# Group index scatters and their index reload queued at routing time and issued in small batches over later loop trips

A Trainium2 kernel in raw Bass, reviewed for correctness before it was run.

## The reference

~~~python
import numpy as np
import jax
import jax.numpy as jnp
def _softmax(x, axis=-1):
    return jax.nn.softmax(x, axis=axis)
def _gelu(x):
    return jax.nn.gelu(x, approximate=True)
def _silu(x):
    return jax.nn.silu(x)
def _sigmoid(x):
    return jax.nn.sigmoid(x)
def _layernorm(x, axis=-1, eps=1e-05):
    m = jnp.mean(x, axis=axis, keepdims=True)
    v = jnp.var(x, axis=axis, keepdims=True)
    return (x - m) / jnp.sqrt(v + eps)
def _scatter_add(tgt, idx, src, axis=0):
    return tgt.at[idx].add(src)
def _segment_sum(src, seg, n):
    return jax.ops.segment_sum(src, seg, n)
kernel_name = 'mk_seq_preln_d1_jaxref_r2_728c2d'
def setup_inputs(seed: int=0):
    np.random.seed(seed)
    _w = jnp.asarray
    def _L0_attn_setup():
        import jax, jax.numpy as jnp
        import numpy as np
        FP32_EPS = 1.1920929e-07
        def rms_norm(x):
            return x * jax.lax.rsqrt(jnp.mean(x * x, axis=-1, keepdims=True) + FP32_EPS)
        key = jax.random.key(seed)
        k1, k2, k3, k4 = jax.random.split(key, 4)
        n_embd, n_qkv = (512, 512)
        B, T = (4, 4096)
        def casted_init(k, out_f, in_f):
            s = 3.0 ** 0.5 * in_f ** (-0.5)
            return jax.random.uniform(k, (out_f, in_f), jnp.float32, -s, s)
        return {'x': jax.random.normal(k1, (B, T, n_embd), jnp.float32), 'w_qkv': casted_init(k2, 3 * n_qkv, n_embd), 'w_swiglu': casted_init(k3, 2 * n_embd, n_qkv), 'w_out': casted_init(k4, n_embd, n_embd)}
    _L0_attn_in = _L0_attn_setup()
    def _L0_ffn_setup():
        import jax, jax.numpy as jnp
        import numpy as np
        E = 8
        K = 2
        B, S, H = (4, 1024, 512)
        key = jax.random.key(seed)
        k1, k2, k3 = jax.random.split(key, 3)
        hidden_states = jax.random.normal(k1, (B, S, H), dtype=jnp.float32)
        weight = jax.random.normal(k2, (E, H, H), dtype=jnp.float32) * 0.02
        bias = jnp.zeros((E, H), dtype=jnp.float32)
        router_weight = jax.random.normal(k3, (E, H), dtype=jnp.float32) * 0.01
        router_bias = jnp.zeros((E,), dtype=jnp.float32)
        return {'hidden_states': hidden_states, 'weight': weight, 'bias': bias, 'router_weight': router_weight, 'router_bias': router_bias}
    _L0_ffn_in = _L0_ffn_setup()
    _d = {'L0_attn_x': _L0_attn_in['x'], 'L0_attn_w_qkv': _L0_attn_in['w_qkv'], 'L0_attn_w_swiglu': _L0_attn_in['w_swiglu'], 'L0_attn_w_out': _L0_attn_in['w_out'], 'L0_ffn_weight': _L0_ffn_in['weight'], 'L0_ffn_bias': _L0_ffn_in['bias'], 'L0_ffn_router_weight': _L0_ffn_in['router_weight'], 'L0_ffn_router_bias': _L0_ffn_in['router_bias']}
    _x0 = _d['L0_attn_x']
    _d['L0_attn_x'] = jax.random.normal(jax.random.fold_in(jax.random.key(seed), 1), (8, 1024, 512), dtype=_x0.dtype)
    del _x0
    return _d
def reference(L0_attn_x, L0_attn_w_qkv, L0_attn_w_swiglu, L0_attn_w_out, L0_ffn_weight, L0_ffn_bias, L0_ffn_router_weight, L0_ffn_router_bias):
    def _L0_attn_ref(x, w_qkv, w_swiglu, w_out):
        import jax, jax.numpy as jnp
        import numpy as np
        FP32_EPS = 1.1920929e-07
        def rms_norm(x):
            return x * jax.lax.rsqrt(jnp.mean(x * x, axis=-1, keepdims=True) + FP32_EPS)
        qkv = jnp.einsum('btd,ed->bte', rms_norm(x), w_qkv)
        q, k, v = jnp.split(qkv, 3, axis=-1)
        q = rms_norm(q)
        k = rms_norm(k)
        w = jnp.exp(k)
        kv = w * v
        w = jnp.cumsum(w, axis=1)
        kv = jnp.cumsum(kv, axis=1)
        y = kv / (w + 1e-06)
        y = jax.nn.sigmoid(q) * y
        uv = jnp.einsum('bte,fe->btf', y, w_swiglu)
        u, g = jnp.split(uv, 2, axis=-1)
        return x + jnp.einsum('btd,ed->bte', u * jax.nn.silu(g), w_out)
    def _L0_ffn_ref(hidden_states, weight, bias, router_weight, router_bias):
        import jax, jax.numpy as jnp
        import numpy as np
        E = 8
        K = 2
        B, S, H = (4, 1024, 512)
        b, s, h = hidden_states.shape
        flat = hidden_states.reshape(b * s, h)
        logits = flat @ router_weight.T + router_bias
        scores = jax.nn.softmax(logits, axis=-1)
        _, topk_idx = jax.lax.top_k(scores, K)
        y = jnp.einsum('th,ehk->tek', flat, weight) + bias[None]
        sel = jnp.take_along_axis(y, topk_idx[:, :, None], axis=1)
        out = sel.sum(axis=1).reshape(b, s, h)
        return out
    x = L0_attn_x
    x = x + _L0_attn_ref(_layernorm(x, axis=-1), L0_attn_w_qkv, L0_attn_w_swiglu, L0_attn_w_out)
    x = x + _L0_ffn_ref(_layernorm(x, axis=-1), L0_ffn_weight, L0_ffn_bias, L0_ffn_router_weight, L0_ffn_router_bias)
    return x
_drawn_inputs = setup_inputs
def setup_inputs(seed=0):
    import zlib
    import numpy as np
    out = dict(_drawn_inputs(seed))
    spreads = {'L0_ffn_bias': (0.0, 0.1), 'L0_ffn_router_bias': (0.0, 0.1)}
    factors = {'L0_attn_w_qkv': 2.906}
    for name, (base, spread) in spreads.items():
        noise = np.random.default_rng([zlib.crc32(name.encode()), seed]).standard_normal(out[name].shape)
        drawn = base * np.exp(spread * noise) if base else spread * noise
        out[name] = jnp.asarray(drawn.astype(out[name].dtype))
    for name, factor in factors.items():
        out[name] = (out[name] * factor).astype(out[name].dtype)
    return out
~~~

## The kernel before

This version passed the check below.

~~~python
import numpy as np
import concourse.bass as bass
from concourse import mybir
from contextlib import ExitStack
T = 64
H = 512
E = 8
GROUPS = [29, 23, 12]
LN_EPS = 1e-05
RMS_EPS = 1.1920929e-07
Q1 = 1.0 + RMS_EPS
Q0 = LN_EPS * RMS_EPS
MAGIC = 12582912.0
HALF = 0.5 - 1.0 / 256.0
def build_program(nc, x, wq, wk, wv, wu, wg, wo, wm, bm, wr, br, consts, out):
    f32, f32r = mybir.dt.float32, mybir.dt.float32r
    bf16, u32, i32 = mybir.dt.bfloat16, mybir.dt.uint32, mybir.dt.int32
    ALU = mybir.AluOpType
    ACT = mybir.ActivationFunctionType
    AX = mybir.AxisListType
    NG = len(GROUPS)
    G0 = [sum(GROUPS[:g]) for g in range(NG)]
    NTS = [2 * n + E - 1 for n in GROUPS]
    J0 = [sum(NTS[:g]) for g in range(NG)]
    NJ = sum(NTS)
    group_of = [g for g in range(NG) for _ in range(GROUPS[g])]
    tile_group = [g for g in range(NG) for _ in range(NTS[g])]
    xd = x.rearrange("b (t p) h -> (b t) p h", p=128)
    od = out.rearrange("b (t p) h -> (b t) p h", p=128)
    wmv = wm.rearrange("e (k p) n -> e p k n", p=128)
    slots = [wk, wv, wq, wg, wu, wo]
    x1d = nc.dram_tensor("x1_scratch", [T * 128, H], f32).ap()
    x1v = x1d.rearrange("(t p) h -> t p h", p=128)
    x2d = [nc.dram_tensor(f"x2_scratch{g}", [GROUPS[g] * 128, H], f32).ap() for g in range(NG)]
    ysd = [nc.dram_tensor(f"y_scratch{g}", [NTS[g] * 128, H], f32).ap() for g in range(NG)]
    ixd = [nc.dram_tensor(f"index_scratch{g}", [NTS[g] * 128, 1], i32).ap() for g in range(NG)]
    ctx = ExitStack()
    with ctx:
        def sb(name, shape, dt=f32):
            return ctx.enter_context(nc.sbuf_tensor(name, shape, dt))
        def sem(name):
            return ctx.enter_context(nc.semaphore(name))
        R = sb("R", [128, E * 4096], f32r)
        F = sb("F", [128, 6 * 512], f32r)
        B = sb("B", [128, 29 * 512])
        def blk(n, m=1):
            return B[:, n * 512:(n + m) * 512]
        Rf, Ff = R[:, :].bitcast(f32), F[:, :].bitcast(f32)
        X = [blk(0), blk(1), blk(2)]
        XS, WT, KVT, EQT, DD = blk(3), blk(4), blk(5), blk(6), blk(7)
        CW, CKV, TH_, S1 = blk(8), blk(9), blk(10), blk(11)
        XX = [blk(12 + n) for n in range(4)]
        X1 = [blk(16), blk(17)]
        X2 = [blk(18), blk(19)]
        X2T = blk(20)
        ST = [blk(21, 4), blk(25, 4)]
        BB = blk(0, 8)
        XG = [blk(8 + n) for n in range(4)]
        YO = [blk(21 + n) for n in range(3)]
        CX = [blk(24 + n) for n in range(3)]
        CA = [blk(12 + n) for n in range(3)]
        CB = [blk(15 + n) for n in range(3)]
        def fr(n):
            return F[:, n * 512:(n + 1) * 512], Ff[:, n * 512:(n + 1) * 512]
        def w3(slot, part, k, lo=0, n=512):
            at = slot * 4096 + part * 2048 + k * 512 + lo
            return R[:, at:at + n]
        junk = sb("junk", [128, 512], bf16)
        ident = sb("ident", [128, 128])
        ones = sb("ones", [128, 128])
        wrs = sb("wrs", [128, 4, E])
        brs = sb("brs", [128, E])
        revf = sb("revf", [128, E])
        seg = sb("seg", [128, E, max(GROUPS)], bf16)
        zt = sb("zt", [128, max(NTS)], i32)
        tok = sb("tok", [128, max(GROUPS)], i32)
        trib = sb("trib", [128, 128], bf16)
        oneb = sb("oneb", [128, 128], bf16)
        eoff = sb("eoff", [128, max(NTS)])
        mh = sb("mh", [128, 2])
        NSR = 8
        mv = sb("mv", [128, NSR, 2])
        nm = sb("nm", [128, NSR])
        pa = sb("pa", [128, NSR, 2])
        pr = sb("pr", [128, NSR, 2])
        r1 = sb("r1", [128, NSR])
        ss = sb("ss", [128, NSR, 2])
        sa = sb("sa", [128, NSR, 2])
        sr = sb("sr", [128, NSR, 2])
        nq = sb("nq", [128, NSR])
        mv2 = sb("mv2", [128, NSR, 2])
        nm2 = sb("nm2", [128, NSR])
        a2 = sb("a2", [128, NSR])
        pr2 = sb("pr2", [128, NSR])
        bst = sb("bst", [128, 6])
        bst2 = sb("bst2", [128, 6])
        L = sb("L", [128, E, T])
        pos = sb("pos", [128, 2, T], u32)
        pot = sb("pot", [128, 2, T], u32)
        idx = sb("idx", [128, NJ], u32)
        etw = sb("etw", [128, NJ], i32)
        etb = sb("etb", [128, NJ], i32)
        names = ["pK", "pV", "pQ", "pG", "pU", "pO", "pX", "pH"]
        pK, pV, pQ, pG, pU, pO, pX, pH = [
            ctx.enter_context(nc.psum_tensor(n, [128, 512], f32)) for n in names]
        done = {}
        plans = {"V": [], "A": [], "P": [], "E": [], "S": []}
        esem = {k: sem(f"s_{k}") for k in plans}
        count = {k: 0 for k in plans}
        seen = {k: {} for k in plans}
        def add(q, label, i, waits, fn):
            count[q] += 1
            done[label, i] = (esem[q], count[q])
            plans[q].append((waits, fn, esem[q], 1))
        dsem = {}
        def dma(q, label, i, ring, waits, fn, n=1):
            key = (label, i % ring)
            s, c = dsem.get(key, (None, 0))
            if s is None:
                s = sem(f"d_{label}_{i % ring}")
            c += 16 * n
            dsem[key] = (s, c)
            done[label, i] = (s, c)
            plans[q].append((waits, fn, s, 16))
        def play(q, e):
            for waits, fn, s, step in plans[q]:
                for label, i in waits:
                    if i < 0:
                        continue
                    ws, v = done[label, i]
                    if seen[q].get(id(ws), 0) < v:
                        seen[q][id(ws)] = v
                        e.wait_ge(ws, v)
                r = fn(e)
                for ins in (r if isinstance(r, list) else [r]):
                    ins.then_inc(s, step)
        chainsem = sem("s_chain")
        chain = [0]
        def link(e, ins):
            chain[0] += 1
            ins.then_inc(chainsem, 1)
            e.wait_ge(chainsem, chain[0])
        v, a, p, pe = nc.vector, nc.scalar, nc.gpsimd, nc.tensor
        cons = [(ident[:, :], consts["ident"]), (trib[:, :], consts["tri"]), (oneb[:, :], consts["oneb"]),
                (revf[:, :], consts["rev"]), (seg[:, :, :], consts["seg"]), (tok[:, :], consts["tok"]),
                (eoff[:, :], consts["jrow"]),
                (wrs[:, :, :], wr.rearrange("(k p) e -> p k e", p=128)),
                (brs[:, :], br.rearrange("(a e) -> a e", a=1).broadcast_to([128, E]))]
        def load_x(i):
            dma("S", "x", i, 3, [("xs", i - 3), ("xx", i - 3), ("stat", i - 3)],
                lambda e: e.dma_start(X[i % 3], xd[i]))
        def load_w(c, src):
            dma("S", "w", c, 2, [("whi", c - 2), ("wlo", c - 2)],
                lambda e: e.dma_start(ST[c % 2].rearrange("p (k n) -> p k n", k=4), src))
        def split_w(c, slot, waits):
            add("A", "whi", c, [("w", c)] + waits,
                lambda e: a.activation(R[:, slot * 4096:slot * 4096 + 2048], ST[c % 2], ACT.Copy))
            add("V", "wlo", c, [("w", c), ("whi", c)] + waits,
                lambda e: v.tensor_tensor(R[:, slot * 4096 + 2048:slot * 4096 + 4096], ST[c % 2],
                                          Rf[:, slot * 4096:slot * 4096 + 2048], ALU.subtract))
        for c in range(1):
            load_x(c)
        dma("S", "const", 0, 1, [], lambda e: [e.dma_start(o, i_) for o, i_ in cons[:1]], 1)
        load_w(0, slots[0].rearrange("(k p) n -> p k n", p=128))
        load_w(1, slots[1].rearrange("(k p) n -> p k n", p=128))
        load_x(1)
        for c in range(2, 6):
            load_w(c, slots[c].rearrange("(k p) n -> p k n", p=128))
        load_x(2)
        dma("S", "const", 1, 2, [], lambda e: [e.dma_start(o, i_) for o, i_ in cons[1:]], len(cons) - 1)
        load_w(6, wmv[6])
        load_w(7, wmv[7])
        add("V", "mh", 0, [], lambda e: v.memset(mh[:, :], -0.5))
        add("V", "ones", 0, [], lambda e: v.memset(ones[:, :], 1.0))
        add("V", "zt", 0, [], lambda e: v.memset(zt[:, :], 0))
        for g in range(NG):
            dma("S", "ix0", g, NG, [("zt", 0)],
                lambda e, g=g: e.dma_start(ixd[g].rearrange("(p j) o -> p (j o)", p=128), zt[:, 0:NTS[g]]))
        def stat(i):
            r = i % NSR
            def f(e):
                link(e, v.bn_stats(bst[:, :], X[i % 3]))
                link(e, v.bn_aggr(mv[:, r, :], bst[:, :]))
                v.tensor_scalar(nm[:, r:r + 1], mv[:, r, 0:1], -1.0, None, ALU.mult)
                v.tensor_scalar(pa[:, r, 0:1], mv[:, r, 1:2], LN_EPS, None, ALU.add)
                return v.tensor_scalar(pa[:, r, 1:2], mv[:, r, 1:2], Q1, Q0, ALU.mult, ALU.add)
            add("V", "stat", i, [("x", i), ("xs", i - NSR), ("xx", i - NSR)], f)
        def pool_x(i):
            r = i % NSR
            add("P", "pr", i, [("stat", i), ("mh", 0)],
                lambda e: p.tensor_tensor(pr[:, r, :], pa[:, r, :], mh[:, :], ALU.pow))
            add("P", "r1", i, [("pr", i)],
                lambda e: p.tensor_scalar(r1[:, r:r + 1], pr[:, r, 0:1], 1.0, None, ALU.add))
            add("P", "xs", i, [("pr", i), ("x", i), ("XT", i - 1)],
                lambda e: p.tensor_scalar(XS, X[i % 3], nm[:, r:r + 1], pr[:, r, 1:2], ALU.add, ALU.mult))
            add("P", "xx", i, [("r1", i), ("x1", i - 4)],
                lambda e: p.tensor_scalar(XX[i % 4], X[i % 3], nm[:, r:r + 1], r1[:, r:r + 1], ALU.add, ALU.mult))
        def transposes(dst, src):
            for k in range(4):
                ins = pe.transpose(dst[:, k * 128:(k + 1) * 128], src[:, k * 128:(k + 1) * 128], ident[:, :])
            return ins
        def pe_x(i):
            add("E", "XT", i, [("const", 0), ("xs", i), ("xl", i - 1), ("lg", i - 5)],
                lambda e: transposes(pX, XS))
        def xh(i):
            add("A", "xh", i, [("XT", i), ("Qm", i - 1)], lambda e: a.activation(fr(0)[0], pX[:, :], ACT.Copy))
        def xl(i):
            add("V", "xl", i, [("xh", i), ("Qm", i - 1)],
                lambda e: v.tensor_tensor(fr(1)[0], pX[:, :], fr(0)[1], ALU.subtract))
        def token_mm(bank, slot, hi, lo):
            for k in range(4):
                th, tl = hi[:, k * 128:(k + 1) * 128], lo[:, k * 128:(k + 1) * 128]
                pe.matmul(bank[:, :], th, w3(slot, 0, k), start=(k == 0), stop=False)
                pe.matmul(bank[:, :], th, w3(slot, 1, k), start=False, stop=False)
                ins = pe.matmul(bank[:, :], tl, w3(slot, 0, k), start=False, stop=(k == 3))
            return ins
        def qkv(i):
            for label, bank, slot, free in (("Km", pK, 0, "scw"), ("Vm", pV, 1, "sckv"), ("Qm", pQ, 2, "den")):
                add("E", label, i, [("xh", i), ("xl", i), (free, i - 1), ("whi", slot), ("wlo", slot)],
                    lambda e, bank=bank, slot=slot: token_mm(bank, slot, fr(0)[0], fr(1)[0]))
        def sq(i, j):
            r = i % NSR
            add("A", f"sq{j}", i, [("Km" if j == 0 else "Qm", i), (f"ra{j}", i - NSR)],
                lambda e: a.activation(junk[:, :], (pK if j == 0 else pQ)[:, :], ACT.Square,
                                       accum_out=ss[:, r, j:j + 1]))
        def rms(i, j):
            r = i % NSR
            add("P", f"ra{j}", i, [(f"sq{j}", i)],
                lambda e: p.tensor_scalar(sa[:, r, j:j + 1], ss[:, r, j:j + 1], 1.0 / H, RMS_EPS, ALU.mult, ALU.add))
            add("P", f"rr{j}", i, [(f"ra{j}", i), ("expk", i - NSR), ("mh", 0)],
                lambda e: p.tensor_tensor(sr[:, r, j:j + 1], sa[:, r, j:j + 1], mh[:, 0:1], ALU.pow))
            if j:
                add("P", "nq", i, [("rr1", i), ("expq", i - NSR)],
                    lambda e: p.tensor_scalar(nq[:, r:r + 1], sr[:, r, 1:2], -1.0, None, ALU.mult))
        def expk(i):
            r = i % NSR
            add("A", "expk", i, [("rr0", i), ("TW", i - 1), ("kv", i - 1)],
                lambda e: a.activation(WT, pK[:, :], ACT.Exp, scale=sr[:, r, 0:1]))
        def expq(i):
            r = i % NSR
            add("A", "expq", i, [("nq", i), ("TQ", i - 1)],
                lambda e: a.activation(EQT, pQ[:, :], ACT.Exp, scale=nq[:, r:r + 1]))
        def kv(i):
            add("V", "kv", i, [("expk", i), ("Vm", i), ("TKV", i - 1)],
                lambda e: v.tensor_tensor(KVT, WT, pV[:, :], ALU.mult))
        def tr(i):
            add("E", "TW", i, [("expk", i)], lambda e: transposes(pK, WT))
            add("E", "TKV", i, [("kv", i)], lambda e: transposes(pV, KVT))
            add("E", "TQ", i, [("expq", i)], lambda e: transposes(pQ, EQT))
        def scan(i):
            for label, t_, bank, buf, init, war in (("scw", "TW", pK, CW, 1e-06, "den"), ("sckv", "TKV", pV, CKV, 0.0, "y")):
                def f(e, bank=bank, buf=buf, init=init):
                    for k in range(4):
                        first = init if i % 8 == 0 else buf[:, k * 128 + 127:k * 128 + 128]
                        ins = v.tensor_tensor_scan(buf[:, k * 128:(k + 1) * 128], ones[:, :],
                                                   bank[:, k * 128:(k + 1) * 128], first, ALU.mult, ALU.add)
                    return ins
                add("V", label, i, [(t_, i), ("ones", 0), (label, i - 1), (war, i - 1)], f)
        def y_chain(i):
            add("V", "den", i, [("TQ", i), ("scw", i), ("yl", i - 1), ("yh", i - 1)],
                lambda e: v.scalar_tensor_tensor(out=DD, in0=pQ[:, :], scalar=1.0, in1=CW, op0=ALU.add, op1=ALU.mult))
            add("V", "rec", i, [("den", i)], lambda e: v.reciprocal(DD, DD))
            add("V", "y", i, [("rec", i), ("sckv", i)], lambda e: v.tensor_tensor(DD, DD, CKV, ALU.mult))
        def yh(i):
            add("A", "yh", i, [("y", i), ("Um", i - 1)], lambda e: a.activation(fr(2)[0], DD, ACT.Copy))
        def yl(i):
            add("P", "yl", i, [("y", i), ("yh", i), ("Um", i - 1)],
                lambda e: p.tensor_tensor(fr(3)[0], DD, fr(2)[1], ALU.subtract))
        def sw(i):
            add("E", "Gm", i, [("yh", i), ("yl", i), ("s1", i - 1), ("th", i - 1), ("whi", 3), ("wlo", 3)],
                lambda e: token_mm(pG, 3, fr(2)[0], fr(3)[0]))
            add("E", "Um", i, [("h", i - 1), ("whi", 4), ("wlo", 4)],
                lambda e: token_mm(pU, 4, fr(2)[0], fr(3)[0]))
        def th(i):
            add("A", "th", i, [("Gm", i), ("s1", i - 1)], lambda e: a.activation(TH_, pG[:, :], ACT.Tanh, scale=0.5))
        def hc(i):
            add("V", "s1", i, [("th", i), ("HT", i - 1)],
                lambda e: v.scalar_tensor_tensor(out=S1, in0=TH_, scalar=1.0, in1=pG[:, :], op0=ALU.add, op1=ALU.mult))
            add("V", "h", i, [("s1", i), ("Um", i)],
                lambda e: v.scalar_tensor_tensor(out=S1, in0=S1, scalar=0.5, in1=pU[:, :], op0=ALU.mult, op1=ALU.mult))
        def pe_h(i):
            add("E", "HT", i, [("h", i), ("hl", i - 1), ("x2t", i - 2)], lambda e: transposes(pH, S1))
        def hh(i):
            add("A", "hh", i, [("HT", i), ("Om", i - 1)], lambda e: a.activation(fr(4)[0], pH[:, :], ACT.Copy))
        def hl(i):
            add("V", "hl", i, [("hh", i), ("Om", i - 1)],
                lambda e: v.tensor_tensor(fr(5)[0], pH[:, :], fr(4)[1], ALU.subtract))
        def om(i):
            add("E", "Om", i, [("hh", i), ("hl", i), ("x1", i - 1), ("whi", 5), ("wlo", 5)],
                lambda e: token_mm(pO, 5, fr(4)[0], fr(5)[0]))
        def x1(i):
            r = i % NSR
            add("V", "x1", i, [("Om", i), ("xx", i), ("x1st", i - 2), ("x2n", i - 2)],
                lambda e: v.scalar_tensor_tensor(out=X1[i % 2], in0=XX[i % 4], scalar=nm[:, r:r + 1], in1=pO[:, :],
                                                 op0=ALU.subtract, op1=ALU.add))
            def f(e):
                link(e, v.bn_stats(bst2[:, :], X1[i % 2]))
                link(e, v.bn_aggr(mv2[:, r, :], bst2[:, :]))
                v.tensor_scalar(nm2[:, r:r + 1], mv2[:, r, 0:1], -1.0, None, ALU.mult)
                return v.tensor_scalar(a2[:, r:r + 1], mv2[:, r, 1:2], LN_EPS, None, ALU.add)
            add("V", "ln", i, [("x1", i), ("x2n", i - NSR)], f)
        def x2n(i):
            r = i % NSR
            add("P", "pr2", i, [("ln", i)],
                lambda e: p.tensor_tensor(pr2[:, r:r + 1], a2[:, r:r + 1], mh[:, 0:1], ALU.pow))
            add("P", "x2n", i, [("pr2", i), ("x2st", i - 2), ("XR", i - 2)],
                lambda e: p.tensor_scalar(X2[i % 2], X1[i % 2], nm2[:, r:r + 1], pr2[:, r:r + 1], ALU.add, ALU.mult))
        def store(i):
            dma("S", "x1st", i, 2, [("x1", i)], lambda e: e.dma_start(x1v[i], X1[i % 2]))
            g = group_of[i]
            at = (i - G0[g]) * 128
            dma("S", "x2st", i, 2, [("x2n", i)], lambda e: e.dma_start(x2d[g][at:at + 128, :], X2[i % 2]))
        def pe_r(i):
            add("E", "XR", i, [("x2n", i), ("hl", min(i + 1, T - 1)), ("x2t", i - 1)], lambda e: transposes(pH, X2[i % 2]))
        def x2t(i):
            add("A", "x2t", i, [("XR", i), ("LG", i - 1)], lambda e: a.activation(X2T, pH[:, :], ACT.Copy))
        def pe_lg(i):
            def f(e):
                for k in range(4):
                    ins = pe.matmul(pX[:, 0:E], X2T[:, k * 128:(k + 1) * 128], wrs[:, k, :], start=(k == 0), stop=(k == 3))
                return ins
            add("E", "LG", i, [("x2t", i), ("xl", min(i + 4, T - 1)), ("const", 1), ("lg", i - 1)], f)
        def lg(i):
            add("V", "lg", i, [("LG", i), ("const", 1)],
                lambda e: v.tensor_tensor(L[:, :, i], pX[:, 0:E], brs[:, :], ALU.add))
        def route(g):
            n, t0, nt, j0 = GROUPS[g], G0[g], NTS[g], J0[g]
            last = t0 + n - 1
            base = 21 if g < NG - 1 else 12
            m = E * n
            def tmp(k, w=m):
                at = (base + k // 2) * 512 + (k % 2) * 256
                return B[:, at:at + w]
            def en(ap):
                return ap.rearrange("p (e t) -> p e t", e=E)
            LL = L[:, :, t0:t0 + n]
            t1, M1, L2, M2, rk, inc, exc, hi = [tmp(k) for k in range(8)]
            Mb = tmp(8).bitcast(bf16)[:, 0:m]
            tot = tmp(9)
            small = tmp(10, 256)
            mx, k1 = small[:, 0:n], small[:, 32:32 + n]
            hs, ls = small[:, 64:64 + n], small[:, 96:96 + n]
            ps = small[:, 128:128 + n]
            cnt, ntl, end, beg = [small[:, 160 + 8 * k:168 + 8 * k] for k in range(4)]
            ejs = (tmp(11), B[:, (base + 6) * 512:(base + 6) * 512 + nt * E])[1]
            ecol = small[:, 192:200]
            def pick(e, Ls, M):
                link(e, v.tensor_reduce(mx, Ls.rearrange("p e t -> p t e"), AX.X, ALU.max))
                link(e, v.tensor_tensor(en(t1), Ls, mx.unsqueeze(1).broadcast_to([128, E, n]), ALU.is_equal))
                link(e, v.tensor_tensor(en(t1), en(t1), revf[:, :].unsqueeze(2).broadcast_to([128, E, n]), ALU.mult))
                link(e, v.tensor_reduce(k1, en(t1).rearrange("p e t -> p t e"), AX.X, ALU.max))
                link(e, v.tensor_tensor(en(M), revf[:, :].unsqueeze(2).broadcast_to([128, E, n]),
                                        k1.unsqueeze(1).broadcast_to([128, E, n]), ALU.is_equal))
            def f1(e):
                pick(e, LL, M1)
                link(e, v.scalar_tensor_tensor(out=en(L2), in0=en(M1), scalar=-3.0e38, in1=LL, op0=ALU.mult, op1=ALU.add))
                pick(e, en(L2), M2)
                return v.tensor_tensor(Mb, M1, M2, ALU.add)
            waits = [("lg", last), ("wlo", 7), ("whi", 7)]
            if g == NG - 1:
                waits += [("x1", last), ("x1st", last), ("x1st", last - 1), ("x2st", last), ("x2st", last - 1),
                          ("XR", last), ("x2n", last)]
            add("V", "rm", g, waits, f1)
            def f2(e):
                pe.matmul(pX[:, 0:m], trib[:, :], Mb, start=True, stop=True)
                return pe.matmul(pX[:, 256:256 + m], oneb[:, :], Mb, start=True, stop=True)
            add("E", "RM", g, [("rm", g), ("lg", last), ("xl", min(last + 4, T - 1)), ("const", 1)], f2)
            def floor_(e, dst, src, mul, extra):
                link(e, v.tensor_scalar(dst, src, mul, extra, ALU.mult, ALU.add))
                link(e, v.tensor_scalar(dst, dst, MAGIC, MAGIC, ALU.add, ALU.subtract))
            def f3(e):
                link(e, v.tensor_copy(rk, pX[:, 0:m]))
                link(e, v.tensor_copy(tot, pX[:, 256:256 + m]))
                link(e, v.tensor_tensor_scan(inc, tmp(12), tot, 0.0, ALU.mult, ALU.add))
                link(e, v.tensor_tensor(exc, inc, tot, ALU.subtract))
                link(e, v.tensor_tensor(rk, rk, exc, ALU.add))
                link(e, v.tensor_copy(cnt, en(inc)[:, :, n - 1]))
                floor_(e, ntl, cnt, 1.0 / 128, 127.0 / 128 - HALF)
                link(e, v.tensor_tensor_scan(end, ones[:, 0:E], ntl, 0.0, ALU.mult, ALU.add))
                link(e, v.tensor_tensor(beg, end, ntl, ALU.subtract))
                link(e, v.tensor_scalar(beg, beg, 128.0, None, ALU.mult))
                link(e, v.tensor_tensor(en(hi), en(rk), beg.unsqueeze(2).broadcast_to([128, E, n]), ALU.add))
                for s, M in ((0, M1), (1, M2)):
                    link(e, v.tensor_tensor(t1, M, hi, ALU.mult))
                    link(e, v.tensor_reduce(ps, en(t1).rearrange("p e t -> p t e"), AX.X, ALU.add))
                    link(e, v.tensor_copy(pos[:, s, t0:t0 + n], ps))
                    floor_(e, hs, ps, 1.0 / 128, -HALF)
                    link(e, v.tensor_scalar(hs, hs, float(1 - 128 * nt), None, ALU.mult))
                    link(e, v.scalar_tensor_tensor(out=ls, in0=ps, scalar=float(nt), in1=hs, op0=ALU.mult, op1=ALU.add))
                    link(e, v.tensor_copy(pot[:, s, t0:t0 + n], ls))
                ej = ejs.rearrange("p (j e) -> p j e", e=E)
                link(e, v.tensor_tensor(ej, eoff[:, 0:nt].unsqueeze(2).broadcast_to([128, nt, E]),
                                        end.unsqueeze(1).broadcast_to([128, nt, E]), ALU.is_ge))
                col = tmp(9)[:, 0:nt]
                link(e, v.tensor_reduce(col, ej, AX.X, ALU.add))
                link(e, v.tensor_scalar(col, col, float(E - 1), None, ALU.min))
                link(e, v.tensor_scalar(etb[:, j0:j0 + nt], col, 512.0, None, ALU.mult))
                return v.tensor_scalar(etw[:, j0:j0 + nt], col, 4096.0, None, ALU.mult)
            def fseg(e):
                return v.tensor_copy(en(tmp(12)), seg[:, :, 0:n])
            add("V", "seg", g, [("rm", g), ("const", 1)], fseg)
            add("V", "pos", g, [("RM", g), ("seg", g)], f3)
            def scat(t, s):
                return lambda e: p.indirect_dma_start(
                    ixd[g], bass.IndirectOffsetOnAxis(ap=pot[:, s, t0 + t:t0 + t + 1], axis=0), tok[:, t:t + 1], None)
            for t in range(n):
                for s in (0, 1):
                    dma("P", f"scat{g}", t * 2 + s, 1, [("pos", g), ("ix0", g), ("const", 1)], scat(t, s))
            dma("S", "ixl", g, 1, [(f"scat{g}", 2 * n - 1)],
                lambda e: e.dma_start(idx[:, j0:j0 + nt].bitcast(i32), ixd[g].rearrange("(p j) o -> p (j o)", p=128)))
        stat(0)
        pool_x(0)
        split_w(0, 0, [])
        pe_x(0)
        xh(0)
        xl(0)
        stat(1)
        pool_x(1)
        for c in range(1, 6):
            split_w(c, c, [])
        ends = [G0[g] + GROUPS[g] - 1 for g in range(NG)]
        for i in range(T + 5):
            on = lambda k: 0 <= k < T
            if on(i - 2):
                pe_h(i - 2)
            if on(i):
                qkv(i)
            if on(i + 1):
                pe_x(i + 1)
            if on(i - 2):
                om(i - 2)
            if on(i - 3):
                pe_r(i - 3)
            if on(i - 1):
                sw(i - 1)
            if on(i - 3):
                pe_lg(i - 3)
            if on(i):
                tr(i)
            if on(i - 2):
                hh(i - 2)
            if on(i):
                sq(i, 0)
                expk(i)
            if on(i - 1):
                yh(i - 1)
            if on(i):
                sq(i, 1)
                expq(i)
            if on(i + 1):
                xh(i + 1)
            if on(i - 3):
                x2t(i - 3)
            if on(i - 1):
                th(i - 1)
            if on(i - 1):
                scan(i - 1)
                y_chain(i - 1)
            if on(i - 2):
                hl(i - 2)
            if on(i + 2):
                stat(i + 2)
            if on(i):
                kv(i)
            if on(i + 1):
                xl(i + 1)
            if on(i - 2):
                x1(i - 2)
            if on(i - 1):
                hc(i - 1)
            if on(i - 3):
                lg(i - 3)
            if on(i):
                rms(i, 0)
            if on(i - 1):
                yl(i - 1)
            if on(i):
                rms(i, 1)
            if on(i + 2):
                pool_x(i + 2)
            if on(i - 2):
                x2n(i - 2)
            if on(i + 3):
                load_x(i + 3)
            if on(i - 2):
                store(i - 2)
            if i == 2:
                split_w(6, 6, [])
                split_w(7, 7, [])
            if i - 3 in ends:
                route(ends.index(i - 3))
        need = {0: ("Km", T - 1), 1: ("Vm", T - 1), 2: ("Qm", T - 1), 3: ("Gm", T - 1), 4: ("Um", T - 1), 5: ("Om", T - 1)}
        nc_last = []
        for n, slot in enumerate(range(6)):
            c = 8 + n
            dma("S", "w", c, 2, [("whi", c - 2), ("wlo", c - 2)] + [("pos", g) for g in range(NG - 1)],
                lambda e, c=c, slot=slot: e.dma_start(ST[c % 2].rearrange("p (k n) -> p k n", k=4), wmv[slot]))
            split_w(c, slot, [need[slot]])
        dma("S", "bb", 0, 1, [("xx", T - 1), ("stat", T - 1), ("TQ", T - 1), ("y", T - 1), ("yh", T - 1), ("yl", T - 1),
                              ("XT", T - 1), ("kv", T - 1)],
            lambda e: e.dma_start(BB.rearrange("p (e n) -> p e n", e=E),
                                  bm.rearrange("(a e) n -> a e n", a=1).broadcast_to([128, E, H])))
        TA = [pX, pH]
        YB = [pK, pV]
        def gather(J):
            g = tile_group[J]
            w = [("ixl", g), ("GT", J - 4)]
            if J < 4:
                w += [("x2st", ends[g] - 1), ("x2st", ends[g]), ("y", T - 1), ("HT", T - 1), ("h", T - 1), ("yl", T - 1)]
            if J in J0:
                w += [("x2st", ends[g] - 1), ("x2st", ends[g])]
            dma("P", "g", J, 4, w, lambda e: p.indirect_dma_start(
                XG[J % 4], None, x2d[g], bass.IndirectOffsetOnAxis(ap=idx[:, J:J + 1], axis=0)))
        def gt(J):
            w = [("g", J), ("gl", J - 2)]
            if J < 2:
                w += [("pos", NG - 1), ("x2t", T - 1), ("lg", T - 1)]
            add("E", "GT", J, w, lambda e: transposes(TA[J % 2], XG[J % 4]))
        def gh(J):
            w = [("GT", J), ("MM", J - 2)]
            if J < 2:
                w += [("Om", T - 1), ("Um", T - 1), ("Qm", T - 1)]
            add("A", "gh", J, w, lambda e: a.activation(fr(2 * (J % 2))[0], TA[J % 2][:, :], ACT.Copy))
        def gl(J):
            add("V", "gl", J, [("gh", J), ("MM", J - 2)],
                lambda e: v.tensor_tensor(fr(2 * (J % 2) + 1)[0], TA[J % 2][:, :], fr(2 * (J % 2))[1], ALU.subtract))
        def mm(J):
            w = [("gh", J), ("gl", J), ("ya", J - 2), ("pos", tile_group[J])]
            if J < 2:
                w += [("whi", c) for c in range(6, 14)] + [("wlo", c) for c in range(6, 14)] + [("y", T - 1), ("sckv", T - 1)]
            def f(e):
                r = e.value_load(etw[0:1, J:J + 1], min_val=0, max_val=(E - 1) * 4096)
                hi, lo = fr(2 * (J % 2))[0], fr(2 * (J % 2) + 1)[0]
                bank = YB[J % 2]
                for k in range(4):
                    wh = R[:, bass.ds(r + k * 512, 512)]
                    pe.matmul(bank[:, :], hi[:, k * 128:(k + 1) * 128], wh, start=(k == 0), stop=False)
                    pe.matmul(bank[:, :], lo[:, k * 128:(k + 1) * 128], wh, start=False, stop=False)
                    wl = R[:, bass.ds(r + (2048 + k * 512), 512)]
                    ins = pe.matmul(bank[:, :], hi[:, k * 128:(k + 1) * 128], wl, start=False, stop=(k == 3))
                return ins
            add("E", "MM", J, w, f)
        def ya(J):
            w = [("MM", J), ("yst", J - 3), ("bb", 0), ("pos", tile_group[J])]
            if J < 3:
                w += [("whi", 13), ("wlo", 13)]
            def f(e):
                r = e.value_load(etb[0:1, J:J + 1], min_val=0, max_val=(E - 1) * 512)
                return v.tensor_tensor(YO[J % 3], YB[J % 2][:, :], BB[:, bass.ds(r, 512)], ALU.add)
            add("V", "ya", J, w, f)
        def yst(J):
            g = tile_group[J]
            at = (J - J0[g]) * 128
            dma("S", "yst", J, 3, [("ya", J)], lambda e: e.dma_start(ysd[g][at:at + 128, :], YO[J % 3]))
        def comb_load(t):
            g = group_of[t]
            w = [("c1", t - 3), ("whi", 13), ("wlo", 13), ("x1st", T - 1), ("x1st", T - 2)]
            dma("S", "cx", t, 3, w + [("ost", t - 3)], lambda e: e.dma_start(CX[t % 3], x1v[t]))
            last = J0[g] + NTS[g] - 1
            for lab, s, buf in (("ca", 0, CA), ("cb", 1, CB)):
                dma("P", lab, t, 3, [("c2", t - 3), ("pos", NG - 1)] + [("yst", last - k) for k in range(3)],
                    lambda e, s=s, buf=buf: p.indirect_dma_start(
                        buf[t % 3], None, ysd[g], bass.IndirectOffsetOnAxis(ap=pos[:, s, t:t + 1], axis=0)))
        def comb(t):
            add("V", "c1", t, [("cx", t), ("ca", t)], lambda e: v.tensor_tensor(CX[t % 3], CX[t % 3], CA[t % 3], ALU.add))
            add("V", "c2", t, [("c1", t), ("cb", t)], lambda e: v.tensor_tensor(CX[t % 3], CX[t % 3], CB[t % 3], ALU.add))
        def ost(t):
            dma("S", "ost", t, 3, [("c2", t)], lambda e: e.dma_start(od[t], CX[t % 3]))
        behind = {J: [] for J in range(NJ)}
        for g in range(NG - 1):
            first, width = J0[g + 1] + 4, NTS[g + 1] - 5
            for n in range(GROUPS[g]):
                behind[first + n * width // GROUPS[g]].append(G0[g] + n)
        for J in range(4):
            gather(J)
        gt(0)
        gh(0)
        gl(0)
        pending = []
        for J in range(NJ):
            if J + 1 < NJ:
                gt(J + 1)
                gh(J + 1)
                gl(J + 1)
            mm(J)
            for t in pending:
                comb(t)
                ost(t)
            pending = []
            ya(J)
            yst(J)
            if J + 4 < NJ:
                gather(J + 4)
            for t in behind[J]:
                comb_load(t)
                pending.append(t)
        for t in pending:
            comb(t)
            ost(t)
        tail = list(range(G0[NG - 1], T))
        for n, t in enumerate(tail):
            comb_load(t)
            if n >= 2:
                comb(tail[n - 2])
                ost(tail[n - 2])
        for t in tail[-2:]:
            comb(t)
            ost(t)
        final = [done["ost", t] for t in (T - 3, T - 2, T - 1)]
        block = ctx.enter_context(nc.Block())
        @block.sync
        def _(e):
            play("S", e)
            for s, c in final:
                e.wait_ge(s, c)
        @block.gpsimd
        def _(e):
            play("P", e)
        @block.scalar
        def _(e):
            play("A", e)
        @block.vector
        def _(e):
            play("V", e)
        @block.tensor
        def _(e):
            play("E", e)
def kernel(**inputs):
    import concourse.bacc as bacc
    from concourse.bass_utils import run_bass_kernel_spmd
    nc = bacc.Bacc("TRN2", target_bir_lowering=False, num_devices=1)
    arrays, aps = {}, {}
    def give(name, a):
        a = np.ascontiguousarray(a)
        arrays[name] = a
        aps[name] = nc.dram_tensor(name, a.shape, mybir.dt.from_np(a.dtype), kind="ExternalInput").ap()
        return aps[name]
    wqkv = np.asarray(inputs["L0_attn_w_qkv"])
    wsw = np.asarray(inputs["L0_attn_w_swiglu"])
    bf = mybir.dt.np(mybir.dt.bfloat16)
    gm, ntm = max(GROUPS), 2 * max(GROUPS) + E - 1
    ar = np.arange(128)
    seg = np.ones((128, E, gm), np.float32)
    seg[:, :, 0] = 0
    consts = {
        "ident": give("c_ident", np.eye(128, dtype=np.float32)),
        "tri": give("c_tri", (ar[:, None] < ar[None, :]).astype(bf)),
        "oneb": give("c_one", np.ones((128, 128), bf)),
        "rev": give("c_rev", np.tile(np.arange(E, 0, -1, dtype=np.float32), (128, 1))),
        "seg": give("c_seg", seg.astype(bf)),
        "tok": give("c_tok", (ar[:, None] + 128 * np.arange(gm)[None, :]).astype(np.int32)),
        "jrow": give("c_jrow", np.tile(np.arange(ntm, dtype=np.float32), (128, 1))),
    }
    x = give("in_x", inputs["L0_attn_x"])
    wq, wk, wv = [give(f"in_w{n}", wqkv[i * H:(i + 1) * H].T) for i, n in enumerate("qkv")]
    wu, wg = [give(f"in_w{n}", wsw[i * H:(i + 1) * H].T) for i, n in enumerate("ug")]
    wo = give("in_wo", np.asarray(inputs["L0_attn_w_out"]).T)
    wm = give("in_wm", inputs["L0_ffn_weight"])
    bm = give("in_bm", inputs["L0_ffn_bias"])
    wr = give("in_wr", np.asarray(inputs["L0_ffn_router_weight"]).T)
    br = give("in_br", inputs["L0_ffn_router_bias"])
    out = nc.dram_tensor("out_0_dram", (8, 1024, H), mybir.dt.float32, kind="ExternalOutput").ap()
    build_program(nc, x, wq, wk, wv, wu, wg, wo, wm, bm, wr, br, consts, out)
    r = run_bass_kernel_spmd(nc, [arrays], core_ids=[0])
    return r.results[0]["out_0_dram"]
~~~

## The change

When a token group is routed, its 2n index scatters and the reload of the tile index table are no longer appended to the GpSimd and sync streams in one burst. They go into a first-in first-out list, drained six at a time per attention trip and one at a time per expert tile from tile 8 onward. GpSimd can then keep serving the attention pipeline between scatters, and the last group's scatters move behind the first expert tiles, which do not need them.

~~~diff
--- before.py
+++ after.py
@@ -404,11 +404,16 @@
                 return lambda e: p.indirect_dma_start(
                     ixd[g], bass.IndirectOffsetOnAxis(ap=pot[:, s, t0 + t:t0 + t + 1], axis=0), tok[:, t:t + 1], None)
             for t in range(n):
                 for s in (0, 1):
-                    dma("P", f"scat{g}", t * 2 + s, 1, [("pos", g), ("ix0", g), ("const", 1)], scat(t, s))
-            dma("S", "ixl", g, 1, [(f"scat{g}", 2 * n - 1)],
-                lambda e: e.dma_start(idx[:, j0:j0 + nt].bitcast(i32), ixd[g].rearrange("(p j) o -> p (j o)", p=128)))
+                    scatters.append((g, lambda c=t * 2 + s, fn=scat(t, s): dma(
+                        "P", f"scat{g}", c, 1, [("pos", g), ("ix0", g), ("const", 1)], fn)))
+            scatters.append((g, lambda: dma("S", "ixl", g, 1, [(f"scat{g}", 2 * n - 1)], lambda e: e.dma_start(
+                idx[:, j0:j0 + nt].bitcast(i32), ixd[g].rearrange("(p j) o -> p (j o)", p=128)))))
+        scatters = []
+        def scatter_some(m):
+            for _ in range(min(m, len(scatters))):
+                scatters.pop(0)[1]()
         stat(0)
         pool_x(0)
         split_w(0, 0, [])
         pe_x(0)
@@ -486,8 +491,10 @@
                 store(i - 2)
             if i == 2:
                 split_w(6, 6, [])
                 split_w(7, 7, [])
+            if i < T:
+                scatter_some(6)
             if i - 3 in ends:
                 route(ends.index(i - 3))
         need = {0: ("Km", T - 1), 1: ("Vm", T - 1), 2: ("Qm", T - 1), 3: ("Gm", T - 1), 4: ("Um", T - 1), 5: ("Om", T - 1)}
         nc_last = []
@@ -590,8 +597,10 @@
             ya(J)
             yst(J)
             if J + 4 < NJ:
                 gather(J + 4)
+            if J >= 8:
+                scatter_some(1)
             for t in behind[J]:
                 comb_load(t)
                 pending.append(t)
         for t in pending:
~~~

## The check

The check is the build for the chip, then a run in the instruction-level simulator with its race detector on. The run must end, and the outputs must be finite and agree with the reference within bounds. The ways it can end:

A. it passes
B. a data race: two accesses to the same memory (SBUF, PSUM or DRAM) that nothing orders, a PSUM bank conflict among them
C. a semaphore race: a wait that different increments can meet, or an increment or clear that is not ordered with a wait and can change what the wait sees
D. deadlock or hang: instructions wait on each other for ever, whether the build finds the cycle, the simulator stops, or the run times out
E. NaN or inf turns up in an output or on the way
F. wrong values: finite, but they differ from the reference by more than the check allows
G. a read of memory that was never written or still holds another tile's data, or an access out of bounds
H. the build refuses the kernel: no space, an operand or instruction that the hardware rules do not allow, or a check of the builder such as low-precision accumulation
I. the chip stops the program with an error

## The review, before the run

**Drain counts (highest risk).** An item still in the list when its consumer's turn comes would hang GpSimd, because `gather` shares its in-order stream with the scatters and waits `("ixl", g)`.
- `route` runs at i = 31, 54 and 66, the first two each after that trip's `scatter_some(6)`.
- Group 0 has 58 scatters and one reload, 59 items. Trips 32 to 41 offer 60 slots, so it empties at i = 41.
- Group 1 has 46+1 = 47 items. Trips 55 to 62 offer 48, and `i < T` holds up to 63.
- Group 2 has 24+1 = 25 items, queued at i = 66, when attention draining is over. Tiles J = 8 to 32 take one each.
- `NTS` is 65, 53, 31 and `J0` is 0, 65, 118. The first group 2 gather is issued at J = 114. Gather 0 comes after group 0's reload, and gather 65 (issued at J = 61) after group 1's.

**Stream cycles.**
- `ixl` 0 blocks sync at i = 41 until GpSimd passes that trip's scatters. Those need `x(43)`, loaded at i = 40, and `x2st(37)`, both earlier in sync.
- `ixl` 1 at i = 62 needs only loads and stores earlier in sync.
- `ixl` 2 stands after `yst(32)`. The last group 2 scatter follows `gather(35)`, which waits `GT(31)`, then `gl(29)`, `MM(27)`, `ya(25)`, `yst(22)`. That store is far ahead in sync. No cycle.

**Ordering lost by the move.** This deserves the least trust. Formerly the group 2 scatters made GpSimd wait for `pos` 2 before gather 0, and `ixl` 2 made sync wait before weight load 8. Both orders are gone, so the explicit waits must suffice.
- Gathers 0 to 3 write `XG`, blocks 8 to 11 (`CW`, `CKV`, `TH_`, `S1`). They wait `("y", T - 1)`, `("h", T - 1)` and `("HT", T - 1)`, covering the last readers of all four. Route 2 has `base` 12 and touches blocks 12 to 18 only.
- Weight loads 8 to 13 write blocks 21 to 28. They wait for the previous splits and for `pos` 0 and 1, the only routes using those blocks.
- `bb` writes blocks 0 to 7. Its `xx`, `stat`, `TQ`, `y`, `yh`, `yl`, `XT` and `kv` waits cover every reader. `TQ` is after `TW` and `TKV` on TensorE.
- `ca` and `cb` reuse blocks 12 to 17 and name `("pos", NG - 1)`.
- `GT` 0 and 1 reuse `pX` and `pH` and also name `("pos", NG - 1)`, which follows `hl(T-1)` on VectorE. `x2t` is waited explicitly.

**Semaphores.** Each `scat{g}` semaphore still gets 16 per scatter, and only the full total is waited (928 for group 0). The index passed as `c` rises in FIFO order, so `done[f"scat{g}", 2 * n - 1]` is the total. `ixl` keeps one semaphore over three loads, waited at 16, 32 and 48. An unconsumed earlier load can share it with a later one, exactly as in the passing version. Group 2's load is now issued much later.

**Data in flight.** `pot`, `pos` and `idx` use separate columns per group, and `ixd[g]` is a separate tensor per group. `ixl` 2 writes `idx` columns 118 to 148 while gathers read lower columns. The reload still follows every scatter of its group, and each scatter follows `ix0` and `pos`.

**Python binding.** `c` and `fn` are bound as lambda defaults. `g`, `n`, `j0` and `nt` are locals of one `route` call and are not rebound. `scatters` is assigned before any `route` call. Waits are resolved in `play`, after all plans exist, so a forward reference such as `("ixl", g)` is legal.

**Numerics, shapes, uninitialised reads.** The instructions and operands are unchanged; only their positions in the streams moved. Unfilled index rows still read the zeros from `ix0`.

Chances: A 91%, B 3%, C 2%, D 2%, E 0.3%, F 0.7%, G 0.5%, H 0.3%, I 0.2%.

Forecast: A

## The result

The version passed the check.

## Which parts matter

Each of these was run through the same check:

- the change without its part at lines 490 to 490 (from `if i - 3 in ends:`) of the kernel before: deadlocked ("DeadlockException: Deadlock detected! / simulate(): machine quiescent with 19 timeline(s) still parked — deadlock: /   core 0 I-19672: parked on SemWait { wait: SyncWait { sync_type: semaphore, id: 121, ant_name: Some("d_g_0"), wait_mode: sem_ge_imm, wait_value: Some(16), wait_reg: None }, receive_overhead_ns: 12 }")

## Why

**Scatters before the gather that needs them.** This place carries the change, and one run tests it. `gather` and the scatters are both added to plan "P", which GpSimd plays in order, and `gather` opens with `w = [("ixl", g), ("GT", J - 4)]`.

Group 0 queues 58 scatters and one reload at i = 31. Trips 32 to 41 drain them through `scatter_some(6)`, before `for J in range(4): gather(J)` is reached.

The run without the part at `if i - 3 in ends:` loses that drain. In code order:
- Gather 0 enters plan "P" first.
- Group 0's scatters follow it in the same plan, at J = 8 to 65, through `scatter_some(1)`.
- Its reload enters plan "S" at J = 66.

Gather 0 waits for the reload. The reload waits for the scatters, and the scatters stand behind gather 0. GpSimd therefore blocks itself.

TensorE is the visible victim. Only `gt` waits on label "g", and value 16 in slot 0 is the first use, so the parked wait on `d_g_0` at 16 is `GT` 0. The other 18 parked timelines are not printed.

**How much margin there is (counts, not run).** One item per attention trip gives 32 drains over trips 32 to 63. That leaves 27 of group 0's items undrained, 26 scatters behind gather 0 and the reload, and the same hang. Two per trip gives 64, which empties group 0 at trip 61, and the tile loop clears the rest in time.

For group 2, the 24 scatters must precede gather 118, issued at J = 114. Starting at J = 8 they end at J = 31, with the reload at J = 32. By position in plan "P" the latest start is J = 90; from 91 the last scatter would stand behind gather 118. With no drain in the tile loop, group 2's reload would never enter a plan, and the lookup `done[label, i]` would fail.

**Reload on the sync stream.** `ixl` 2 stands after `yst(32)`. Its last scatter follows gather 35, which reaches back through `GT` 31 to stores well before `yst(32)`. A dependence of that scatter on a later store would have closed a cycle; none is present.

**Orders that used to come free.** Group 2's scatters no longer hold gather 0 until `pos` 2, and `ixl` 2 no longer holds weight load 8. Explicit waits carry the reuse.
- Gathers 0 to 3 overwrite `CW`, `CKV`, `TH_` and `S1`. They wait `("y", T - 1)`, `("h", T - 1)` and `("HT", T - 1)`, which come at or after the last readers. Route 2 has `base` 12 and stays in blocks 12 to 18.
- Weight loads 8 to 13 write blocks 21 to 28 and wait `("pos", g) for g in range(NG - 1)`, the only routes there.
- `ca` and `cb` reuse blocks 12 to 17 and wait `("pos", NG - 1)`.
- `GT` 0 and 1 reuse `pX` and `pH` and wait `("pos", NG - 1)`.

Some of these waits are doubled by orders that remain: weight load 8 still follows `ixl` 1 on sync, and gather 0 still follows `x2n(T-1)` on GpSimd. The `GT` 0 wait on `pos` 2 is different: the old order covered it through gather 0, and no other wait ahead of `GT` 0 now orders it after the reads of `pX` in `pos` 2. No run drops any of these waits. The pass under the race detector agrees with the waits being enough.

**Counts and bindings.** `dma` adds to the running total when the list item is popped. First-in first-out order makes `done[f"scat{g}", 2 * n - 1]` the full total, 928 for group 0. `c` and `fn` are bound as lambda defaults. A bare loop variable would have given every entry the last column.

**Not settled.** No run leaves out the tile-loop drain or any single wait. No timing is shown, so the evidence does not say whether the spreading helps.

## On a chip

All three index reloads share one semaphore, and by gather 0 two have been issued with no wait on the first between them. The skill page "DMA: Bandwidth & Descriptors" warns that increments of two transfers in flight on one semaphore can fill a wait before the earlier data lands. The code issues the two reloads about twenty trips apart, as the version before also did; nothing shown tests it on a chip.

## The review in hindsight

The forecast was right. The deciding step was the drain count: "Trips 32 to 41 offer 60 slots, so it empties at i = 41", tied to the statement that a late item "would hang GpSimd, because `gather` shares its in-order stream with the scatters and waits `("ixl", g)`". The run without the attention-loop drain ended in the deadlock that this reasoning predicts.

The second sound step was to list what the old position had ordered implicitly and to match each reused block to an explicit wait.

One gap is small. The cycle check for `ixl` 0 followed GpSimd's direct waits on sync, `x(43)` and `x2st(37)`, but not those reached through other engines. For example, `x2n(39)` needs `ln(39)` and `x1(39)`, which waits `("x1st", i - 2)`, a store issued at i = 39. It is earlier in the sync stream, so the conclusion stands.

## What to carry to other kernels

When work is moved from a burst into a queue drained over later trips, count items against slots up to the first consumer in the same in-order stream. A consumer that waits for producers placed behind it in that stream hangs, and the parked wait that is reported may sit on another engine. Also list every order the old position gave for free, and find the explicit wait that now replaces it.
